# Attention stage: a second copy of the softmax exponentials in the offsets' PSUM bank, read by the Vector engine's message products, with new cross-engine waits

A Trainium2 kernel in raw Bass, reviewed for correctness before it was run.

## The reference

~~~python
import numpy as np
import jax
import jax.numpy as jnp
def _softmax(x, axis=-1):
    return jax.nn.softmax(x, axis=axis)
def _gelu(x):
    return jax.nn.gelu(x, approximate=True)
def _silu(x):
    return jax.nn.silu(x)
def _sigmoid(x):
    return jax.nn.sigmoid(x)
def _layernorm(x, axis=-1, eps=1e-05):
    m = jnp.mean(x, axis=axis, keepdims=True)
    v = jnp.var(x, axis=axis, keepdims=True)
    return (x - m) / jnp.sqrt(v + eps)
def _scatter_add(tgt, idx, src, axis=0):
    return tgt.at[idx].add(src)
def _segment_sum(src, seg, n):
    return jax.ops.segment_sum(src, seg, n)
kernel_name = 'mk_gnn_ffn_d2_gnn_r32_84ba40'
def setup_inputs(seed: int=0):
    np.random.seed(seed)
    _w = jnp.asarray
    def _rec_inputs():
        import jax
        import jax.numpy as jnp
        _gk = jax.random.key(seed)
        x = -0.0002117 + 1 * jax.random.normal(jax.random.fold_in(_gk, 1), (3125, 256), jnp.float32)
        src = jax.random.randint(jax.random.fold_in(_gk, 2), (50000,), 0, 3125, jnp.int32)
        dst = jax.random.randint(jax.random.fold_in(_gk, 3), (50000,), 0, 3125, jnp.int32)
        _o = jnp.argsort(dst, stable=True)
        src = src[_o]
        dst = dst[_o]
        edge_attr_3 = -1.09012e-05 + 0.99985 * jax.random.normal(jax.random.fold_in(_gk, 12), (50000, 3), jnp.float32)
        edge_weight = jax.random.uniform(jax.random.fold_in(_gk, 14), (50000,), jnp.float32, 0.0, 1)
        return (x, src, dst, edge_attr_3, edge_weight)
    x, src, dst, edge_attr_3, edge_weight = _rec_inputs()
    def _L0_gnn_setup():
        import jax, jax.numpy as jnp
        import numpy as np
        N_NODES = 3125
        key = jax.random.key(seed)
        k = jax.random.split(key, 7)
        N, E, F_IN, F_OUT = (N_NODES, 100000, 256, 256)
        stdv = 1.0 / np.sqrt(F_OUT)
        return {'x': jax.random.normal(k[0], (N, F_IN), dtype=jnp.float32), 'edge_row': jax.random.randint(k[1], (E,), 0, N, dtype=jnp.int32), 'edge_col': jax.random.randint(k[2], (E,), 0, N, dtype=jnp.int32), 'edge_val': jax.random.uniform(k[3], (E,), dtype=jnp.float32), 'weight': jax.random.uniform(k[4], (F_IN, F_OUT), dtype=jnp.float32, minval=-stdv, maxval=stdv), 'learnable_diag': 0.01 * jax.random.normal(k[5], (F_IN,), dtype=jnp.float32), 'bias': jax.random.uniform(k[6], (F_OUT,), dtype=jnp.float32, minval=-stdv, maxval=stdv)}
    _L0_gnn_all = _L0_gnn_setup()
    _L0_gnn_in = {k: v for k, v in _L0_gnn_all.items() if k in ('weight', 'learnable_diag', 'bias')}
    del _L0_gnn_all
    def _L0_ffn_setup():
        import jax, jax.numpy as jnp
        import numpy as np
        B, S, H, F, E, K = (8, 128, 256, 512, 16, 2)
        EPS = 1e-05
        key = jax.random.key(seed)
        ks = jax.random.split(key, 9)
        sc = 0.02
        return {'x': jax.random.normal(ks[0], (B, S, H), dtype=jnp.float32), 'gate_w': jax.random.normal(ks[1], (H, E), dtype=jnp.float32) * sc, 'gate_b': jnp.zeros((E,), dtype=jnp.float32), 'w1': jax.random.normal(ks[2], (E, H, F), dtype=jnp.float32) * sc, 'b1': jnp.zeros((E, F), dtype=jnp.float32), 'w2': jax.random.normal(ks[3], (E, F, H), dtype=jnp.float32) * sc, 'b2': jnp.zeros((E, H), dtype=jnp.float32), 'gamma': jnp.ones((H,), dtype=jnp.float32), 'beta': jnp.zeros((H,), dtype=jnp.float32)}
    _L0_ffn_all = _L0_ffn_setup()
    _L0_ffn_in = {k: v for k, v in _L0_ffn_all.items() if k in ('gate_w', 'gate_b', 'w1', 'b1', 'w2', 'b2', 'gamma', 'beta')}
    del _L0_ffn_all
    def _L1_gnn_setup():
        import jax, jax.numpy as jnp
        import numpy as np
        N = 50000
        E = 12500
        IN = 256
        H = 8
        D = 32
        EF = 3
        key = jax.random.key(seed)
        ks = jax.random.split(key, 8)
        x = jax.random.normal(ks[0], (N, IN), dtype=jnp.float32)
        edge_index = jax.random.randint(ks[1], (2, E), 0, N, dtype=jnp.int64)
        edge_attr = jax.random.normal(ks[2], (E, EF), dtype=jnp.float32)
        W = jax.random.normal(ks[3], (H * D, IN), dtype=jnp.float32) * np.float32(np.sqrt(2.0 / (IN + H * D)))
        a_src = jax.random.normal(ks[4], (H, D), dtype=jnp.float32) * np.float32(np.sqrt(2.0 / (H + D)))
        a_dst = jax.random.normal(ks[5], (H, D), dtype=jnp.float32) * np.float32(np.sqrt(2.0 / (H + D)))
        edge_W = jax.random.normal(ks[6], (H * D, EF), dtype=jnp.float32) * np.float32(np.sqrt(2.0 / (EF + H * D)))
        edge_b = jnp.zeros((H * D,), dtype=jnp.float32)
        bias = jnp.zeros((H * D,), dtype=jnp.float32)
        return {'x': x, 'W': W, 'a_src': a_src, 'a_dst': a_dst, 'edge_W': edge_W, 'edge_b': edge_b, 'bias': bias, 'edge_attr': edge_attr, 'edge_index': edge_index}
    _L1_gnn_all = _L1_gnn_setup()
    _L1_gnn_in = {k: v for k, v in _L1_gnn_all.items() if k in ('W', 'a_src', 'a_dst', 'edge_W', 'edge_b', 'bias')}
    del _L1_gnn_all
    def _L1_ffn_setup():
        import jax, jax.numpy as jnp
        import numpy as np
        C = 256
        HID = 1024
        E = 8
        TEMP = 1.0
        key = jax.random.key(seed)
        ks = jax.random.split(key, 7)
        x = jax.random.normal(ks[0], (8, 512, C), dtype=jnp.float32)
        W1 = jax.random.normal(ks[1], (C, HID), dtype=jnp.float32) * 0.02
        b1 = jnp.zeros((HID,), dtype=jnp.float32)
        Wg = jax.random.normal(ks[2], (HID, E), dtype=jnp.float32) * 0.02
        bg = jnp.zeros((E,), dtype=jnp.float32)
        Wd = jax.random.normal(ks[3], (E, HID, C), dtype=jnp.float32) * 0.02
        bd = jnp.zeros((E, C), dtype=jnp.float32)
        return {'x': x, 'W1': W1, 'b1': b1, 'Wg': Wg, 'bg': bg, 'Wd': Wd, 'bd': bd}
    _L1_ffn_all = _L1_ffn_setup()
    _L1_ffn_in = {k: v for k, v in _L1_ffn_all.items() if k in ('W1', 'b1', 'Wg', 'bg', 'Wd', 'bd')}
    del _L1_ffn_all
    return {'x': x, 'src': src, 'dst': dst, 'edge_attr_3': edge_attr_3, 'edge_weight': edge_weight, 'L0_gnn_weight': _L0_gnn_in['weight'], 'L0_gnn_learnable_diag': _L0_gnn_in['learnable_diag'], 'L0_gnn_bias': _L0_gnn_in['bias'], 'L0_ffn_gate_w': _L0_ffn_in['gate_w'], 'L0_ffn_gate_b': _L0_ffn_in['gate_b'], 'L0_ffn_w1': _L0_ffn_in['w1'], 'L0_ffn_b1': _L0_ffn_in['b1'], 'L0_ffn_w2': _L0_ffn_in['w2'], 'L0_ffn_b2': _L0_ffn_in['b2'], 'L0_ffn_gamma': _L0_ffn_in['gamma'], 'L0_ffn_beta': _L0_ffn_in['beta'], 'L1_gnn_W': _L1_gnn_in['W'], 'L1_gnn_a_src': _L1_gnn_in['a_src'], 'L1_gnn_a_dst': _L1_gnn_in['a_dst'], 'L1_gnn_edge_W': _L1_gnn_in['edge_W'], 'L1_gnn_edge_b': _L1_gnn_in['edge_b'], 'L1_gnn_bias': _L1_gnn_in['bias'], 'L1_ffn_W1': _L1_ffn_in['W1'], 'L1_ffn_b1': _L1_ffn_in['b1'], 'L1_ffn_Wg': _L1_ffn_in['Wg'], 'L1_ffn_bg': _L1_ffn_in['bg'], 'L1_ffn_Wd': _L1_ffn_in['Wd'], 'L1_ffn_bd': _L1_ffn_in['bd']}
def reference(x, src, dst, edge_attr_3, edge_weight, L0_gnn_weight, L0_gnn_learnable_diag, L0_gnn_bias, L0_ffn_gate_w, L0_ffn_gate_b, L0_ffn_w1, L0_ffn_b1, L0_ffn_w2, L0_ffn_b2, L0_ffn_gamma, L0_ffn_beta, L1_gnn_W, L1_gnn_a_src, L1_gnn_a_dst, L1_gnn_edge_W, L1_gnn_edge_b, L1_gnn_bias, L1_ffn_W1, L1_ffn_b1, L1_ffn_Wg, L1_ffn_bg, L1_ffn_Wd, L1_ffn_bd):
    import jax
    import jax.numpy as jnp
    def _L0_gnn_ref(x, edge_row, edge_col, edge_val, weight, learnable_diag, bias):
        import jax, jax.numpy as jnp
        import numpy as np
        N_NODES = 3125
        gathered = edge_val[:, None] * x[edge_col]
        e1 = jax.ops.segment_sum(gathered, edge_row, num_segments=N_NODES)
        e2 = e1 * (learnable_diag + 1.0)
        e4 = x - e2
        out = e4 @ weight + bias
        return out
    def _L0_ffn_ref(x, gate_w, gate_b, w1, b1, w2, b2, gamma, beta):
        import jax, jax.numpy as jnp
        import numpy as np
        B, S, H, F, E, K = (8, 128, 256, 512, 16, 2)
        EPS = 1e-05
        gate_logits = x @ gate_w + gate_b
        topk_vals, topk_idx = jax.lax.top_k(gate_logits, K)
        topk_w = jax.nn.softmax(topk_vals, axis=-1)
        h = jax.nn.relu(jnp.einsum('bsh,ehf->bsef', x, w1) + b1)
        expert_out = jnp.einsum('bsef,efh->bseh', h, w2) + b2
        sel = jnp.take_along_axis(expert_out, topk_idx[:, :, :, None], axis=2)
        moe = jnp.sum(topk_w[..., None] * sel, axis=2)
        y = x + moe
        mu = jnp.mean(y, axis=-1, keepdims=True)
        var = jnp.var(y, axis=-1, keepdims=True)
        return (y - mu) / jnp.sqrt(var + EPS) * gamma + beta
    def _L1_gnn_ref(x, W, a_src, a_dst, edge_W, edge_b, bias, edge_attr, edge_index):
        import jax, jax.numpy as jnp
        import numpy as np
        N = 50000
        E = 12500
        IN = 256
        H = 8
        D = 32
        EF = 3
        n = x.shape[0]
        h = (x @ W.T).reshape(n, H, D)
        src, dst = (edge_index[0], edge_index[1])
        h_src = h[src]
        h_dst = h[dst]
        alpha = jnp.einsum('ehd,hd->eh', h_src, a_src) + jnp.einsum('ehd,hd->eh', h_dst, a_dst)
        enc = jax.nn.relu(edge_attr @ edge_W.T + edge_b).reshape(-1, H, D)
        alpha = alpha + jnp.sum(enc * h_dst, axis=-1)
        alpha = jnp.where(alpha >= 0, alpha, 0.2 * alpha)
        amax = jax.ops.segment_max(alpha, dst, num_segments=n)
        ex = jnp.exp(alpha - amax[dst])
        denom = jax.ops.segment_sum(ex, dst, num_segments=n)
        attn = ex / jnp.maximum(denom[dst], 1e-10)
        out = jax.ops.segment_sum(h_src * attn[..., None], dst, num_segments=n)
        return out.reshape(n, H * D) + bias
    def _L1_ffn_ref(x, W1, b1, Wg, bg, Wd, bd):
        import jax, jax.numpy as jnp
        import numpy as np
        C = 256
        HID = 1024
        E = 8
        TEMP = 1.0
        orig_shape = x.shape
        xf = x.reshape(-1, orig_shape[-1])
        H = jax.nn.gelu(xf @ W1 + b1, approximate=False)
        probs = jax.nn.softmax((H @ Wg + bg) / TEMP, axis=-1)
        assign = jnp.argmax(probs, axis=-1)
        out = jnp.zeros_like(xf)
        for e in range(Wd.shape[0]):
            y = H @ Wd[e] + bd[e]
            sel = (assign == e)[:, None]
            out = out + jnp.where(sel, probs[:, e:e + 1] * y, 0.0)
        return out.reshape(orig_shape)
    edge_index = jnp.stack([src, dst])
    x = x + _L0_gnn_ref(_layernorm(x, axis=-1), src, dst, edge_weight, L0_gnn_weight, L0_gnn_learnable_diag, L0_gnn_bias)
    x = x + _L0_ffn_ref(_layernorm(x, axis=-1)[None], L0_ffn_gate_w, L0_ffn_gate_b, L0_ffn_w1, L0_ffn_b1, L0_ffn_w2, L0_ffn_b2, L0_ffn_gamma, L0_ffn_beta)[0]
    x = x + _L1_gnn_ref(_layernorm(x, axis=-1), L1_gnn_W, L1_gnn_a_src, L1_gnn_a_dst, L1_gnn_edge_W, L1_gnn_edge_b, L1_gnn_bias, edge_attr_3, edge_index)
    x = x + _L1_ffn_ref(_layernorm(x, axis=-1)[None], L1_ffn_W1, L1_ffn_b1, L1_ffn_Wg, L1_ffn_bg, L1_ffn_Wd, L1_ffn_bd)[0]
    return x
_drawn_inputs = setup_inputs
def setup_inputs(seed=0):
    import zlib
    import numpy as np
    out = dict(_drawn_inputs(seed))
    spreads = {'L0_ffn_gate_b': (0.0, 0.317),
     'L0_ffn_b1': (0.0, 0.8),
     'L0_ffn_b2': (0.0, 0.297),
     'L0_ffn_gamma': (1.0, 0.2),
     'L0_ffn_beta': (0.0, 0.1),
     'L1_gnn_edge_b': (0.0, 0.371),
     'L1_gnn_bias': (0.0, 0.1),
     'L1_ffn_b1': (0.0, 0.8),
     'L1_ffn_bg': (0.0, 0.8),
     'L1_ffn_bd': (0.0, 0.8)}
    factors = {'L0_gnn_learnable_diag': 6.414, 'L1_ffn_W1': 7.327, 'L1_ffn_Wg': 7.704, 'L1_ffn_Wd': 8.0}
    for name, (base, spread) in spreads.items():
        noise = np.random.default_rng([zlib.crc32(name.encode()), seed]).standard_normal(out[name].shape)
        drawn = base * np.exp(spread * noise) if base else spread * noise
        out[name] = jnp.asarray(drawn.astype(out[name].dtype))
    for name, factor in factors.items():
        out[name] = (out[name] * factor).astype(out[name].dtype)
    return out
~~~

## The kernel before

This version passed the check below.

Parts that the change does not touch are left out, as marked.

~~~python
import concourse.bass as bass
from concourse import mybir
from concourse.alu_op_type import AluOpType as ALU
from contextlib import ExitStack, contextmanager
F32 = mybir.dt.float32
I32 = mybir.dt.int32
BF16 = mybir.dt.bfloat16
ACT = mybir.ActivationFunctionType
AX = mybir.AxisListType.X
P = 128
N = 3125
C = 256
KC = C // P
NT = (N + P - 1) // P
NPAD = NT * P
E = 50000
EP, EJ = 125, 400
EW = EP // 16 * 16
G = 4
GE = G * P
NG = (E + NT * (GE - 1)) // GE
UE, GU, UQ = 2 * P, 2, G // 2
NU = (E + NT * (UE - 1)) // UE
NUG = (NU + GU - 1) // GU
assert NU == NUG * GU
H, D = 8, 32
# ... lines 27 to 31 left out
EPS = 1e-5
RW = C + 4
DUMP = E + GE
BG = 4
NB = (NUG + BG - 1) // BG
BC, BU = BG * G, BG * GU
ET = 2 * G * P + P
ZROW = NPAD
BIG = 2.0 ** 100
# ... lines 41 to 54 left out
class Pool_:
    def __init__(self, nc, ctx, tag):
        self.nc, self.ctx, self.tag = nc, ctx, tag
    def sb(self, name, shape, dt=F32):
        return self.ctx.enter_context(self.nc.sbuf_tensor(f"{self.tag}_{name}", shape, dt))
    def ps(self, name, shape, dt=F32):
        return self.ctx.enter_context(self.nc.psum_tensor(f"{self.tag}_{name}", shape, dt))
    def sem(self, name):
        sem = self.nc.alloc_semaphore(f"{self.tag}_{name}")
# ... lines 64 to 66 left out
def reuse_semaphores(nc):
    nc.clear_and_free_semaphores(list(spent))
    spent.clear()
    nc.all_engine_barrier()
def bc(ap, at, n):
    shape = list(ap.shape)
    ap = ap.unsqueeze(at)
# ... lines 74 to 100 left out
def window_ends(link, V, total_ps, w, size):
    K = NT
# ... lines 103 to 112 left out
def window_columns(link, V, cst, w, size, window, wide):
    K = NT
# ... lines 115 to 128 left out
def plan_edges(nc, a, A, cst, ek, rec1, tab1, mtab, mask, seen, buckets, starts, gbs, ewz, x, s_x, mean, scale, unsorted, dump):
    K = NT
# ... lines 131 to 153 left out
    with nc.Block() as block:
# ... lines 155 to 204 left out
        def _(dve):
# ... lines 206 to 247 left out
            window_ends(link, V, total_ps[0], w, GE)
            window_columns(link, V, cst, w, GE, cst["ip"][:, 0:1], wide[0]).then_inc(s_wide, 1)
            dve.wait_ge(s_sums, 2)
            dve.wait_ge(s_wide, 1)
            window_ends(link, V, total_ps[1], w, UE)
            window_columns(link, V, cst, w, UE, cst["ip"][:, 0:1], wide[1]).then_inc(s_wide, 1)
            dve.wait_ge(s_wide, 2)
            window_columns(link, V, cst, w, UE, later[:, 0:1], wide[2]).then_inc(s_wide, 1)
            dve.wait_ge(s_row, 1)
            window_rows(link, V, row_ps[0], buckets[0], starts[0], gbs[0][0:1, :], NG, 2 * P)
# ... lines 258 to 264 left out
        def _(pe):
# ... lines 266 to 282 left out
            for k, (to, at, rows) in enumerate(((0, 0, NG), (1, 0, P), (1, P, NU - P))):
                pe.wait_ge(s_wide, k + 1)
                for m in range(2):
                    last = nc.tensor.transpose(row_ps[to][:, m * 2 * P + at:m * 2 * P + at + rows], wide[k][0:rows, m, :],
# ... lines 287 to 404 left out
def message_rows(nc, a, A, cst, n, tab1, starts, buckets, gbs, dump, mtab, etab, segtab, ix1, penn, wts, s_w1, s_wts,
                 x, mean, scale, agg):
    H8 = H
    RO, RL, ES, SR = 4, 7, 8, 3 * BG
# ... lines 409 to 450 left out
    with nc.Block() as block:
        @block.sync
        def _(sp):
# ... lines 454 to 496 left out
            for k in range(2):
                sp.wait_ge(s_segst[k], 16 * ((NB - k + 1) // 2))
        @block.vector
        def _(dve):
# ... lines 501 to 533 left out
            def hots(g):
# ... lines 535 to 537 left out
                V.tensor_tensor(et[g % ES][:, 0:G * P].rearrange("p (q d) -> p q d", q=G), bc(cst["iota"][:], 1, G),
                                bc(rows[:, g % SR, :, 1], 2, P), ALU.is_equal).then_inc(s_hot, 1)
            def messages(g):
                dve.wait_ge(s_mm, g + 1)
                if g >= RS:
                    dve.wait_ge(s_free[g % RS], 16 * G * (g // RS))
                V.tensor_tensor(rw[g % RS][:, :, 0:C], p_m[g % 2][:], bc(rows[:, g % SR, :, 6], 2, C), ALU.mult).then_inc(s_rw, 1)
            def segments(t):
                w = len(groups(t)) * G * H8
# ... lines 547 to 553 left out
            def counts(t):
                w = len(groups(t)) * G
                dve.wait_ge(s_cnt, t + 1)
                V.tensor_scalar(penn[:, t * BC:t * BC + w], p_cnt[:, 0:w], -1.0, BIG, ALU.add, ALU.mult).then_inc(s_penn, 1)
            def own_rows():
                V.tensor_tensor(shift[:], mean[:], scale[:], ALU.mult).then_inc(s_shift, 1)
# ... lines 560 to 608 left out
        def _(pe):
            T = nc.tensor
# ... lines 611 to 682 left out
        def _(act):
            S = nc.scalar
# ... lines 685 to 692 left out
            def replicate(t):
# ... lines 694 to 697 left out
                if t:
                    act.wait_ge(s_line, t)
                S.copy(prep[:, 0:w, :], bc(flat(t)[:, :, 1], 2, H8)).then_inc(s_prep, 1)
                act.wait_ge(s_fields, t + 1)
                if t >= 2:
                    act.wait_ge(s_rct, BG * (t - 1))
                S.copy(rcb[t % 2][:, 0:w, 0:3 * PF].rearrange("p c (i f) -> p c i f", f=PF),
                       bc(fields[t % 2][:, 0:w, :], 2, 3)).then_inc(s_rcb, 1)
            def ids(g):
                if g % BG == 0:
# ... lines 708 to 759 left out
TB = 5
TURNS = NT // TB
HW = H * (D + 1)
HR = C + H
HN = C + H
HP = C + 2 * H
PF = 10
def row_broadcast(sp, to, vec, sem):
    sp.dma_start(to, vec.unsqueeze(0).broadcast_to([P] + list(vec.shape))).then_inc(sem, 16)
SMALL = 9
# ... lines 770 to 809 left out
def nodes0(nc, a, cst, wts, s_wts, x, n, agg, ntab, logits):
# ... lines 811 to 819 left out
    AHEAD, BEHIND = 2, 8
    with nc.Block() as block:
# ... lines 822 to 830 left out
        def _(dve):
# ... lines 832 to 849 left out
            def take(c):
                dve.wait_ge(s_l, (c + 1) * TB)
                V.tensor_tensor(logits[:, c * TB:(c + 1) * TB, :], p_l[:, 0:TB * E0].rearrange("p (t e) -> p t e", e=E0),
                                bc(wts["bg"][:], 1, TB), ALU.add).then_inc(s_took, 1)
            dve.wait_ge(s_wts, 16 * SMALL)
            link(V.tensor_scalar(wts["dg"][:], wts["dg"][:], 1.0, None, ALU.add))
# ... lines 856 to 870 left out
        def _(pe):
            T = nc.tensor
# ... lines 873 to 917 left out
        def _(act):
            S = nc.scalar
# ... lines 920 to 939 left out
def gate(nc, tag, cst, logits, K, keys, weights):
    ranks = len(weights)
    with ExitStack() as ctx:
# ... lines 943 to 946 left out
        with nc.Block() as block:
            @block.vector
            def _(dve):
# ... lines 950 to 967 left out
                else:
                    V.tensor_tensor(logits[:], logits[:], bc(top[0][:], 2, K), ALU.subtract).then_inc(s_arg, 1)
                    dve.wait_ge(s_exp, 1)
                    link(V.tensor_reduce(weights[0], logits[:], AX, ALU.add))
                    link(V.reciprocal(weights[0], weights[0]))
            @block.scalar
            def _(act):
                act.wait_ge(s_arg, 1)
                to = top[1] if ranks == 2 else logits
                nc.scalar.activation(to[:], to[:], ACT.Exp).then_inc(s_exp, 1)
def route(nc, a, cst, keys, ranks, K, S, experts, gather_at, scatter_at, first_load=None):
    J = ranks * NT
# ... lines 980 to 987 left out
    JP = 5
    PARTS = J // JP
# ... lines 990 to 993 left out
    with nc.Block() as block:
# ... lines 995 to 1005 left out
        def _(dve):
# ... lines 1007 to 1031 left out
            for i in range(PARTS):
# ... lines 1033 to 1037 left out
                link(V.tensor_scalar(to[:, :, 2, :], to[:, :, 0, :], cst["ip"][:, 0:1], None, ALU.mult))
                V.tensor_tensor(hot[i % 2][:], bc(cst["iota"][:], 1, JP), bc(lane[:, js], 2, P), ALU.is_equal).then_inc(s_hot, 1)
            link(V.tensor_tensor(cmp, bc(cst["iota"][0:1, 0:S], 2, K), bc(ends[0:1], 1, S), ALU.is_ge))
            link(V.tensor_reduce(gbf[:], cmp, AX, ALU.add))
# ... lines 1042 to 1063 left out
def run_experts(nc, a, cst, tiles, count, experts, gather_at, scatter_at, rows_table, w1, b1t, FC, w2, b2, func, ytable,
                ready, extra):
    RS = 3
    two, slots = range(2), range(RS)
    HB = (FC * P + 511) // 512
# ... lines 1069 to 1072 left out
    s_turned, s_xt, s_hidden, s_ht, s_y, s_ys, s_go, s_own1, s_bias, s_own2 = (
        a.sem(m) for m in ("turned", "xt", "hidden", "ht", "y", "ys", "go", "own1", "bias", "own2"))
    s_rows, s_out = ([a.sem(f"{m}{s}") for s in slots] for m in ("rows", "out"))
    own1, own2 = a.sb("own1", [P, KC, FC * P]), a.sb("own2", [P, FC, C])
    bias = [a.sb(f"bias{s}", [P, FC]) for s in two]
    s_extra = a.sem("extra")
    with nc.Block() as block:
        @block.gpsimd
        def _(pool):
            def gather(t):
                if t >= RS:
                    pool.wait_ge(s_turned, t - RS + 1)
                    pool.sem_inc(s_go, 1)
                nc.gpsimd.indirect_dma_start(
                    rows[t % RS][:], None, rows_table,
                    bass.IndirectOffsetOnAxis(ap=gather_at[:, t:t + 1], axis=0)).then_inc(s_rows[t % RS], 16)
            def scatter(t):
                pool.wait_ge(s_ys, t + 1)
                pool.sem_inc(s_go, 1)
                to = bass.IndirectOffsetOnAxis(ap=scatter_at[:, t:t + 1], axis=0)
                nc.gpsimd.indirect_dma_start(ytable, to, ys[t % RS][:], None).then_inc(s_out[t % RS], 16)
# ... lines 1094 to 1104 left out
        def _(dve):
            V = nc.vector
# ... lines 1107 to 1143 left out
        def _(pe):
            T = nc.tensor
# ... lines 1146 to 1182 left out
        def _(act):
            S = nc.scalar
# ... lines 1185 to 1204 left out
def last_experts(nc, a, cst, tiles, experts, gather_at, scatter_at, table, w2, b2, out, s_w2, s_old):
    RS, YS = 6, 3
# ... lines 1207 to 1210 left out
    turned, y = [a.ps(f"turned{s}", [P, FC1, P]) for s in two], [a.ps(f"y{s}", [P, 512]) for s in two]
    s_turned, s_ht, s_y, s_ys, s_go, s_own2, s_part = (a.sem(m) for m in ("turned", "ht", "y", "ys", "go", "own2", "part"))
    s_rows, s_out = ([a.sem(f"{m}{s}") for s in range(k)] for m, k in (("rows", RS), ("out", YS)))
    with nc.Block() as block:
        @block.gpsimd
        def _(pool):
            def gather(t):
                if t >= RS:
                    pool.wait_ge(s_ys, t - RS + 1)
                    pool.sem_inc(s_go, 1)
                nc.gpsimd.indirect_dma_start(
                    rows[t % RS][:], None, table,
                    bass.IndirectOffsetOnAxis(ap=gather_at[:, t:t + 1], axis=0)).then_inc(s_rows[t % RS], 16)
            def scatter(t):
                pool.wait_ge(s_ys, t + 1)
                pool.sem_inc(s_go, 1)
                nc.gpsimd.indirect_dma_start(
                    out, bass.IndirectOffsetOnAxis(ap=scatter_at[:, t:t + 1], axis=0), ys[t % YS][:], None,
# ... lines 1229 to 1241 left out
        def _(dve):
            V = nc.vector
# ... lines 1244 to 1273 left out
        def _(pe):
            T = nc.tensor
# ... lines 1276 to 1299 left out
        def _(act):
            S = nc.scalar
# ... lines 1302 to 1310 left out
def nodes1(nc, a, cst, A, wts, s_wts, x, n_table, ytable, wt, hparts, hdram, acc):
    two = range(2)
    got = [[a.sb(f"got{r}{c}", [P, TB, C])[:] for c in range(TURNS)] for r in two]
    got.append([acc[:, c * TB:(c + 1) * TB, 0:C] for c in range(TURNS)])
    n2 = [a.sb(f"n2{s}", [P, TB, C]) for s in two]
    w, av, minus = a.sb("w", [P, KC, HP]), a.sb("av", [P, 2, C]), a.sb("minus", [P, P], BF16)
# ... lines 1317 to 1328 left out
    with nc.Block() as block:
# ... lines 1330 to 1350 left out
        def _(dve):
# ... lines 1352 to 1379 left out
            for k, to in ((0, w[:, :, H + C:HP]), (1, w[:, :, 0:H])):
                link(V.tensor_tensor(tmp[:], w[:, :, H:H + C], bc(av[:, k, :], 1, KC), ALU.mult))
                link(V.tensor_reduce(to, tmp[:].rearrange("p k (h d) -> p k h d", d=D), AX, ALU.add))
            dve.sem_inc(s_wa, 1)
# ... lines 1384 to 1392 left out
        def _(pe):
            T = nc.tensor
# ... lines 1395 to 1442 left out
        def _(act):
            S = nc.scalar
# ... lines 1445 to 1470 left out
            def clear(i):
                S.copy(acc[:, i, :], none[:]).then_inc(s_clear, 1)
            act.wait_ge(s_pw, 1)
            S.copy(w[:, :, H:H + C], p_w[:]).then_inc(s_w, 1)
# ... lines 1475 to 1498 left out
def ffn0(nc, cst, A, wts, s_w1, x, ntab, logits, wt):
    ytab = nc.dram_tensor("ytab0", (2 * NPAD + S0 * P, C), F32, kind="Internal").ap()
# ... lines 1501 to 1532 left out
HT = F1 + C + 1
CT = 4
CTURNS = (NT + CT - 1) // CT
def hidden1(nc, a, cst, A, x, acc, front):
# ... lines 1537 to 1551 left out
    s_store, s_bi, s_back, s_hr = (a.sem(m) for m in ("store", "bi", "back", "hr"))
    s_kept = [a.sem(f"kept{s}") for s in range(RS)]
    def tiles(c):
        return range(c * CT, min(c * CT + CT, NT))
    def wide(c):
        return len(tiles(c)) * P
    with nc.Block() as block:
        @block.sync
        def _(sp):
# ... lines 1561 to 1573 left out
            def store_units(m):
                lo, hi, at = tiles(m // 2)[0], tiles(m // 2)[-1] + 1, m % 2 * half * P
                sp.wait_ge(s_hr, (m + 1) * half)
                sp.dma_start(table[lo * P:hi * P, at:at + half * P].rearrange("(t p) f -> p t f", p=P),
                             hr[m % RS][:, 0:hi - lo, :]).then_inc(s_kept[m % RS], 16)
            store_x(0)
            store_x(1)
# ... lines 1581 to 1586 left out
            for k in range(RS):
                sp.wait_ge(s_kept[k], 16 * ((2 * CTURNS - k + RS - 1) // RS))
        @block.vector
        def _(dve):
            link, V = Chain(dve, s_chain), nc.vector
            sums = acc[:].rearrange("p t (h d) -> p t h d", d=D + 1)
            def node(i):
                to = part[i % 2]
                link(V.tensor_tensor(to[:].rearrange("p (h d) -> p h d", d=D), sums[:, i, :, 0:D],
                                     bc(den[:, i, :], 2, D), ALU.mult))
                link(V.tensor_tensor(to[:], to[:], bi[:], ALU.add))
                link(V.tensor_tensor(x[:, i, :], x[:, i, :], to[:], ALU.add))
# ... lines 1599 to 1605 left out
            def units_back(j):
                c, m, f = j // FC1, j // half, j % half
                dve.wait_ge(s_back, j + 1)
                if f == 0 and m >= RS:
                    dve.wait_ge(s_kept[m % RS], 16 * (m // RS))
                V.tensor_copy(hr[m % RS][:, 0:len(tiles(c)), f * P:(f + 1) * P],
                              p_r[j % 2][:, 0:wide(c)].rearrange("p (t m) -> p t m", m=P)).then_inc(s_hr, 1)
            link(V.tensor_scalar(den[:], sums[:, :, :, D], 1e-10, None, ALU.max))
            link(V.reciprocal(den[:], den[:]))
# ... lines 1615 to 1631 left out
            dve.wait_ge(s_l, CTURNS)
            link(V.tensor_tensor(logits[:], p_l[:, 0:NT * E1].rearrange("p (t e) -> p t e", e=E1), bc(bg[:], 1, NT), ALU.add))
        @block.tensor
        def _(pe):
            T = nc.tensor
# ... lines 1637 to 1644 left out
            def hidden(j):
# ... lines 1646 to 1649 left out
                for k in range(KC):
                    last = T.matmul(p_h[j % 2][:, 0:wide(c)], w1[:, k, f * P:(f + 1) * P], xt[c % 2][:, k, 0:wide(c)],
                                    start=(k == 0), stop=(k == KC - 1))
                last.then_inc(s_h, 1)
# ... lines 1654 to 1661 left out
            def gates(j):
                c, f = j // FC1, j % FC1
                pe.wait_ge(s_ht, j + 1)
                if f == 0 and c:
                    pe.wait_ge(s_flip, c)
                T.matmul(p_g[0:E1, 0:wide(c)], wg[:, f, :], ht[j % 2][:, 0:wide(c)], start=(f == 0),
                         stop=(f == FC1 - 1)).then_inc(s_g, 1)
            def back(c):
# ... lines 1670 to 1692 left out
        def _(act):
            S = nc.scalar
# ... lines 1695 to 1700 left out
            def units(j):
                c, f = j // FC1, j % FC1
                act.wait_ge(s_h, j + 1)
                if j >= 2:
                    act.wait_ge(s_back, j - 1)
                    act.wait_ge(s_g, j - 1)
                S.activation(ht[j % 2][:, 0:wide(c)], p_h[j % 2][:, 0:wide(c)], ACT.Gelu, bias=b1t[:, f:f + 1]).then_inc(s_ht, 1)
            def flips(c):
                act.wait_ge(s_g, (c + 1) * FC1)
                if c >= 2:
                    act.wait_ge(s_l, c - 1)
                S.copy(flip[c % 2][:, 0:wide(c)], p_g[0:E1, 0:wide(c)]).then_inc(s_flip, 1)
            act.wait_ge(s_b1, 1)
            S.copy(b1t[:], p_l[:, 0:FC1]).then_inc(s_bt, 1)
# ... lines 1715 to 1735 left out
def attention(nc, a, cst, etab, segtab, ewz, ix1, penn, gb, keep, hparts, hdram, acc, spare):
    RS, SE, TS = 12, 10, 4
    two = range(2)
    LAG = 7
    BK = BU + 1
    ids, turns = a.sb("ids", [P, NU + 1]), a.sb("turns", [P, H * BK + 1], BF16)
    tops, ahead = (a.sb(m, [P, H, BK], BF16) for m in ("tops", "ahead"))
    hz = [a.sb(f"hz{s}", [P, ET], BF16) for s in range(SE)]
    seg = [a.sb(f"seg{s}", [P, 2, P], BF16) for s in two]
    hot = [a.sb(f"hot{s}", [P, G, P]) for s in two]
    rows = a.sb("rows", [P, RS, G, HR])
    enc = [a.sb(f"enc{s}", [P, G, C]) for s in two]
    al = [a.sb(f"al{s}", [P, BC, H]) for s in two]
    run, back = a.sb("run", [P, P]), a.sb("back", [P, P], BF16)
    cand = a.sb("cand", [P, BC, H])
    ntop = [a.sb(f"ntop{s}", [P, H, BK], BF16) for s in two]
    fall = [a.sb(f"fall{s}", [P, H]) for s in two]
    total = [a.sb(f"total{s}", [P, HW])[:] for s in two] + [lent[:, 0:HW] for lent in spare]
    ex = [a.sb(f"ex{s}", [P, BC, H]) for s in two]
    msg = [a.sb(f"msg{s}", [P, G, HW]) for s in two]
    p_h = a.ps("p_h", [P, G, C])
    p_z = a.ps("p_z", [P, G, C])
    p_acc = [a.ps(f"p_acc{s}", [P, 512]) for s in two]
    p_adst = a.ps("p_adst", [P, 512])
    p_top = a.ps("p_top", [P, 512])
    p_line, p_back, a_top, a_edge = (p_top[:, k * P:(k + 1) * P] for k in range(4))
    (s_z, s_enc, s_h, s_prod, s_red, s_adst, s_al, s_line, s_chain, s_rb, s_back, s_backc, s_top, s_new, s_fall, s_edge,
     s_dif, s_ex, s_msg, s_wide, s_acc, s_add, s_go, s_weight, s_kept) = (a.sem(m) for m in (
         "z", "enc", "h", "prod", "red", "adst", "al", "line", "chain", "rb", "back", "backc", "top", "new", "fall", "edge",
         "dif", "ex", "msg", "wide", "acc", "add", "go", "weight", "kept"))
    s_rows, s_hz, s_seg = ([a.sem(f"{m}{s}") for s in range(k)] for m, k in (("rows", RS), ("hz", SE), ("seg", 2)))
    def groups(t):
        return range(t * BG, min(t * BG + BG, NUG))
    def hot_of(g, q):
        return hz[g % SE][:, q * P:(q + 1) * P]
    def hott_of(g, q):
        return hz[g % SE][:, (G + q) * P:(G + q + 1) * P]
    with nc.Block() as block:
        @block.sync
        def _(sp):
            for g in range(NUG):
                t = g // BG
                if g % BG == 0:
                    w = len(groups(t)) * G * H
                    if t >= 2:
                        sp.wait_ge(s_rb, t - 1)
                    sp.dma_start(seg[t % 2][0:w], segtab[t, 0:w]).then_inc(s_seg[t % 2], 16)
                if g >= SE:
                    sp.wait_ge(s_wide, g - SE + 1)
                    sp.wait_ge(s_edge, (g - SE) // BG + 1)
                sp.dma_start(hz[g % SE][:], etab[g]).then_inc(s_hz[g % SE], 16)
        @block.gpsimd
        def _(pool):
            for g in range(NUG):
                if g >= RS:
                    pool.wait_ge(s_msg, g - RS + 1)
                for q in range(G):
                    nc.gpsimd.indirect_dma_start(
# ... lines 1794 to 1796 left out
        def _(pe):
            T = nc.tensor
            own = {}
            def own_tiles(g):
                own[g] = []
                for u in range(g * GU, (g + 1) * GU):
                    b = pe.value_load(gb[0:1, u:u + 1], min_val=0, max_val=NT - 1)
                    own[g].append(hparts[:, bass.ds(b, 1), :, :].rearrange("p a k c -> p (a k) c"))
            def encoders(g):
                pe.wait_ge(s_hz[g % SE], 16 * (g // SE + 1))
                if g:
                    pe.wait_ge(s_enc, g)
                for i in range(G // 2):
                    last = T.matmul(p_z[:, 2 * i:2 * i + 2, :], hz[g % SE][:, 2 * G * P:ET], ewz[:, 2 * i:2 * i + 2, :],
                                    start=True, stop=True)
                last.then_inc(s_z, 1)
            def destinations(g):
                if g:
                    pe.wait_ge(s_prod, g)
                for q in range(G):
                    for k in range(3):
                        last = T.matmul(p_h[:, q, :], hott_of(g, q), own[g][q // UQ][:, k, H:HN], start=(k == 0), stop=(k == 2))
                last.then_inc(s_h, 1)
            def offsets(g):
                if g >= BG:
                    pe.wait_ge(s_al, g // BG)
                for q in range(G):
                    c = g % BG * G + q
                    for k in range(3):
                        last = T.matmul(p_adst[:, c * H:(c + 1) * H], hott_of(g, q), own[g][q // UQ][:, k, 0:H],
                                        start=(k == 0), stop=(k == 2))
                last.then_inc(s_adst, 1)
            def line(t):
                w = len(groups(t)) * G * H
                pe.wait_ge(s_al, t + 1)
                T.transpose(p_line[0:w, 0:P], al[t % 2][:].rearrange("p c h -> p (c h)")[:, 0:w],
                            cst["ident"][:]).then_inc(s_line, 1)
            def turn_back(t):
                w = len(groups(t)) * G * H
                pe.wait_ge(s_rb, t + 1)
                T.transpose(p_back[:, 0:w], run[0:w, :], cst["ident"][0:w, 0:w]).then_inc(s_back, 1)
            def tops(t):
                pe.wait_ge(s_backc, t + 1)
                for g in groups(t):
                    for q in range(G):
                        c = g % BG * G + q
                        last = T.matmul(a_top[:, c * H:(c + 1) * H], hot_of(g, q), back[:, c * H:(c + 1) * H],
                                        start=True, stop=True)
                last.then_inc(s_top, 1)
            def edge_tops(t):
                pe.wait_ge(s_new, t + 1)
# ... lines 1848 to 1853 left out
            def sums(g):
                pe.wait_ge(s_msg, g + 1)
                pe.wait_ge(s_wide, g + 1)
                pe.wait_ge(s_weight, g + 1)
                for u in range(g * GU, (g + 1) * GU):
                    if u >= 2:
                        pe.wait_ge(s_add, u - 1)
                    for r in range(UQ):
                        q = u % GU * UQ + r
                        last = T.matmul(p_acc[u % 2][:, 0:HW], hot[g % 2][:, q, :], msg[g % 2][:, q, :],
                                        start=(r == 0), stop=(r == UQ - 1))
                    last.then_inc(s_acc, 1)
            own_tiles(0)
            encoders(0)
            destinations(0)
            for s in range(NUG + LAG + 3):
                t, j = s // BG, s % BG
                if j == 0 and 0 < t <= NB:
                    line(t - 1)
                if j == 1 and 0 < t <= NB:
                    tops(t - 1)
                if s < NUG:
                    offsets(s)
                if s + 1 < NUG:
                    own_tiles(s + 1)
                    encoders(s + 1)
                    destinations(s + 1)
                if j == 0 and 0 < t <= NB:
                    turn_back(t - 1)
                if j == 1 and 0 < t <= NB:
                    edge_tops(t - 1)
                if 0 <= s - LAG - 1 < NUG:
                    sums(s - LAG - 1)
        @block.scalar
        def _(act):
            S = nc.scalar
            def encodings(g):
                act.wait_ge(s_z, g + 1)
                if g >= 2:
                    act.wait_ge(s_red, g - 1)
                S.activation(enc[g % 2][:], p_z[:], ACT.Relu).then_inc(s_enc, 1)
            def weights(g):
                t, j = g // BG, g % BG
                if j == 0:
                    act.wait_ge(s_ex, t + 1)
                if g >= 2:
                    act.wait_ge(s_acc, (g - 1) * GU)
                S.copy(msg[g % 2][:].rearrange("p q (h d) -> p q h d", d=D + 1)[:, :, :, D:D + 1],
                       ex[t % 2][:, j * G:(j + 1) * G, :].unsqueeze(3)).then_inc(s_weight, 1)
            def widen(g):
                act.wait_ge(s_hz[g % SE], 16 * (g // SE + 1))
                if g >= 2:
                    act.wait_ge(s_acc, (g - 1) * GU)
                S.copy(hot[g % 2][:], hz[g % SE][:, 0:G * P].rearrange("p (q d) -> p q d", q=G)).then_inc(s_wide, 1)
            def copy_back(t):
                w = len(groups(t)) * G * H
                act.wait_ge(s_back, t + 1)
                S.copy(back[:, 0:w], p_back[:, 0:w]).then_inc(s_backc, 1)
            def falls(t):
                act.wait_ge(s_new, t + 1)
                S.activation(fall[t % 2][:], fall[t % 2][:], ACT.Exp).then_inc(s_fall, 1)
            def keep_totals(g):
                for u in range(g * GU, (g + 1) * GU):
                    b = act.value_load(gb[0:1, u:u + 1], min_val=0, max_val=NT - 1)
                    act.wait_ge(s_add, u + 1)
                    if u:
                        act.wait_ge(s_kept, u)
                    S.copy(acc[:, bass.ds(b, 1), :].rearrange("p a c -> p (a c)"), total[u % TS][:]).then_inc(s_kept, 1)
            def exponents(t):
                w = len(groups(t)) * G
                act.wait_ge(s_dif, t + 1)
                S.activation(ex[t % 2][:, 0:w], al[t % 2][:, 0:w], ACT.Exp).then_inc(s_ex, 1)
            encodings(0)
            widen(0)
            for s in range(NUG + LAG + 3):
                t, j = s // BG, s % BG
                if 0 <= s - LAG - 3 < NUG:
                    keep_totals(s - LAG - 3)
                if s + 1 < NUG:
                    encodings(s + 1)
                if j == 0 and 0 < t <= NB:
                    copy_back(t - 1)
                if j == 1 and 0 < t <= NB:
                    falls(t - 1)
                if j == 2 and 0 < t <= NB:
                    exponents(t - 1)
                if 0 <= s - LAG < NUG:
                    weights(s - LAG)
                if 0 < s - LAG < NUG:
                    widen(s - LAG)
            act.wait_ge(s_kept, NU)
        @block.vector
        def _(dve):
            link, V = Chain(dve, s_chain), nc.vector
            def same_windows():
                link(V.memset(ids[:], 1.0))
                link(V.tensor_copy(ids[:, 1:NU + 1], keep[:]))
                link(V.tensor_tensor(keep[:], ids[:, 1:NU + 1], ids[:, 0:NU], ALU.is_equal))
            def products(g):
# ... lines 1953 to 1956 left out
                dve.wait_ge(s_prod, g + 1)
                V.tensor_reduce(al[t % 2][:, j * G:(j + 1) * G, :].rearrange("p q h -> p (q h)"),
                                e[:].rearrange("p q (h d) -> p (q h) d", h=H), AX, ALU.add).then_inc(s_red, 1)
            def alphas(t):
                gs = groups(t)
                w, at = len(gs) * G, slice(gs[0] % RS, gs[0] % RS + len(gs))
                to = al[t % 2][:, 0:w]
                dve.wait_ge(s_red, gs[-1] + 1)
                dve.wait_ge(s_adst, gs[-1] + 1)
                link(V.tensor_tensor(to, to, p_adst[:, 0:w * H].rearrange("p (c h) -> p c h", h=H), ALU.add))
                for g in gs:
                    dve.wait_ge(s_rows[g % RS], 16 * G * (g // RS + 1))
# ... lines 1969 to 1976 left out
            def maxima(t):
                gs = groups(t)
                n, w = len(gs) * GU, len(gs) * G
                top, of = ntop[t % 2], turns[:, 0:H * BK].rearrange("p (h k) -> p h k", k=BK)
                link(V.tensor_scalar(of[:, :, 1:n + 1], bc(keep[:, t * BU:t * BU + n], 1, H), -1.0, 2.0 * BIG, ALU.add, ALU.mult))
                if n < BU:
                    link(V.memset(of[:, :, n + 1], -2.0 * BIG))
                dve.wait_ge(s_top, t + 1)
                link(V.tensor_tensor(cand[:, 0:w], a_top[:, 0:w * H].rearrange("p (c h) -> p c h", h=H),
                                     bc(penn[:, t * BC:t * BC + w], 2, H), ALU.add))
                link(V.tensor_reduce(tops[:, :, 1:n + 1].rearrange("p h u -> p u h"),
                                     cand[:, 0:w].rearrange("p (u q) h -> p u h q", q=UQ), AX, ALU.max))
                link(V.tensor_tensor_scan(ahead[:].rearrange("p h k -> p (h k)"), turns[:, 0:H * BK],
                                          tops[:].rearrange("p h k -> p (h k)"), 0.0, ALU.add, ALU.max))
                link(V.tensor_tensor_scan(top[:].rearrange("p h k -> p (h k)")[:, ::-1], turns[:, 1:H * BK + 1][:, ::-1],
                                          ahead[:].rearrange("p h k -> p (h k)")[:, ::-1], 0.0, ALU.add, ALU.max))
                link(V.scalar_tensor_tensor(fall[t % 2][:], tops[:, :, 0], turns[:, 1:2], top[:, :, 1], ALU.add,
                                            ALU.subtract))
                V.tensor_copy(tops[:, :, 0], top[:, :, n]).then_inc(s_new, 1)
                dve.wait_ge(s_new, t + 1)
            def differences(t):
                w = len(groups(t)) * G
                dve.wait_ge(s_edge, t + 1)
                V.tensor_tensor(al[t % 2][:, 0:w], al[t % 2][:, 0:w], a_edge[:, 0:w * H].rearrange("p (c h) -> p c h", h=H),
                                ALU.subtract).then_inc(s_dif, 1)
            def messages(g):
                t, j = g // BG, g % BG
                dve.wait_ge(s_ex, t + 1)
                if g >= 2:
                    dve.wait_ge(s_acc, (g - 1) * GU)
                V.tensor_tensor(msg[g % 2][:].rearrange("p q (h d) -> p q h d", d=D + 1)[:, :, :, 0:D],
                                rows[:, g % RS, :, 0:C].rearrange("p q (h d) -> p q h d", d=D),
                                bc(ex[t % 2][:, j * G:(j + 1) * G, :], 3, D), ALU.mult).then_inc(s_msg, 1)
            def gathered(u):
                t, j = u // BU, u % BU
                last, to = total[(u - 1) % TS], total[u % TS]
                if u >= TS:
                    dve.wait_ge(s_kept, u - TS + 1)
                if j == 0:
                    dve.wait_ge(s_fall, t + 1)
                    link(V.tensor_tensor(to[:].rearrange("p (h d) -> p h d", d=D + 1),
                                         last[:].rearrange("p (h d) -> p h d", d=D + 1), bc(fall[t % 2][:], 2, D + 1), ALU.mult))
                    dve.wait_ge(s_acc, u + 1)
                    V.tensor_tensor(to[:], to[:], p_acc[u % 2][:, 0:HW], ALU.add).then_inc(s_add, 1)
                else:
                    dve.wait_ge(s_acc, u + 1)
                    V.scalar_tensor_tensor(to[:], last[:], keep[:, u:u + 1], p_acc[u % 2][:, 0:HW], ALU.mult,
                                           ALU.add).then_inc(s_add, 1)
                dve.wait_ge(s_add, u + 1)
            same_windows()
            link(V.memset(tops[:], -BIG))
            link(V.memset(turns[:], -2.0 * BIG))
            link(V.memset(total[TS - 1][:], 0.0))
            for s in range(NUG + LAG + 3):
                t, j = s // BG, s % BG
                if s < NUG:
                    products(s)
                if j == 0 and 0 < t <= NB:
                    segments(t - 1)
                if j == 1 and 0 < t <= NB:
                    maxima(t - 1)
                if j == 2 and 0 < t <= NB:
                    differences(t - 1)
                if 0 <= s - LAG - 2 < NUG:
                    for u in range((s - LAG - 2) * GU, (s - LAG - 1) * GU):
                        gathered(u)
                if 0 <= s - LAG < NUG:
                    messages(s - LAG)
                if s < NUG and (j == BG - 1 or s == NUG - 1):
                    alphas(t)
def build(nc, A, out):
    spent.clear()
    with ExitStack() as ctx:
# ... lines 2050 to 2058 left out
        tab1 = nc.dram_tensor("tab1", (E + GE, 8), F32, kind="Internal").ap()
        mtab = nc.dram_tensor("mtab", (DUMP + 3 * BG * GE, RW), F32, kind="Internal").ap()
        ntab = nc.dram_tensor("ntab", (NPAD, C), F32, kind="Internal").ap()
        hdram = nc.dram_tensor("hdram", (NPAD + P, HR), F32, kind="Internal").ap()
        etab = nc.dram_tensor("etab", (NUG, P, ET), BF16, kind="Internal").ap()
        segtab = nc.dram_tensor("segtab", (NB, P, 2, P), BF16, kind="Internal").ap()
        x = top.sb("x", [P, NT, C])
        with ExitStack() as cx:
# ... lines 2067 to 2103 left out
            reuse_semaphores(nc)
            acc = Pool_(nc, cx, "sum").sb("acc", [P, NT, HW])
            with ExitStack() as c0:
                hparts = Pool_(nc, c0, "heads").sb("parts", [P, NT, 3, HN], BF16)
                with ExitStack() as c1:
                    nodes1(nc, Pool_(nc, c1, "upd1"), cst, A, wts, s_wts, x, ntab, ytab, wt, hparts, hdram, acc)
                with ExitStack() as c1:
                    attention(nc, Pool_(nc, c1, "att"), cst, etab, segtab, ewz, ix1, penn, gb[1], buckets[1], hparts, hdram, acc,
                              [wts["wn"][:].rearrange("p k c -> p (k c)"), wts["gabe"][:].rearrange("p r c -> p (r c)")])
            reuse_semaphores(nc)
            f = Pool_(nc, cx, "ffn1")
            front = dict(wt=f.sb("wt", [P, NT]), w2=f.sb("w2", [P, E1, FC1, C]), b2b=f.sb("b2b", [P, E1, C]),
                         logits=f.sb("logits", [P, NT, E1]), s_w2=f.sem("w2"),
                         table=nc.dram_tensor("htab", (NPAD, HT), F32, kind="Internal").ap())
            with ExitStack() as c0:
                hidden1(nc, Pool_(nc, c0, "hid1"), cst, A, x, acc, front)
            ffn1(nc, cst, out, front)
_INS = ['x', 'src', 'dst', 'edge_attr_3', 'edge_weight', 'L0_gnn_weight', 'L0_gnn_learnable_diag', 'L0_gnn_bias',
# ... lines 2122 to 2124 left out
_OUT = ((N, C), 'float32')
def kernel(**inputs):
# ... lines 2127 to 2131 left out
    for name in _INS:
        a = np.ascontiguousarray(inputs[name])
        arrays[f"in_{name}"] = a
        args[name] = nc.dram_tensor(f"in_{name}", a.shape, mybir.dt.from_np(a.dtype), kind="ExternalInput").ap()
    out = nc.dram_tensor("out_dram", _OUT[0], F32, kind="ExternalOutput").ap()
# ... lines 2137 to 2140 left out
~~~

## The change

The exponentials of each four-group block are now computed twice on the Scalar engine: once into spare columns of the `p_adst` PSUM bank for the Vector engine's `messages`, and once into the SBUF tile `ex` for the Scalar engine's own `weights`. The message product then reads one operand from SBUF and one from PSUM. Because the bank is also written by the offset matmuls and read by `alphas`, extra waits on `s_adst`, `s_ex` and `s_msg` make the three engines take turns on it. A new semaphore, `s_exc`, signals that the SBUF copy is ready.

~~~diff
--- before.py
+++ after.py
@@ -1757,13 +1757,14 @@
     p_z = a.ps("p_z", [P, G, C])
     p_acc = [a.ps(f"p_acc{s}", [P, 512]) for s in two]
     p_adst = a.ps("p_adst", [P, 512])
     p_top = a.ps("p_top", [P, 512])
+    p_ex = [p_adst[:, (s + 1) * BC * H:(s + 2) * BC * H].rearrange("p (c h) -> p c h", h=H) for s in two]
     p_line, p_back, a_top, a_edge = (p_top[:, k * P:(k + 1) * P] for k in range(4))
     (s_z, s_enc, s_h, s_prod, s_red, s_adst, s_al, s_line, s_chain, s_rb, s_back, s_backc, s_top, s_new, s_fall, s_edge,
-     s_dif, s_ex, s_msg, s_wide, s_acc, s_add, s_go, s_weight, s_kept) = (a.sem(m) for m in (
+     s_dif, s_ex, s_exc, s_msg, s_wide, s_acc, s_add, s_go, s_weight, s_kept) = (a.sem(m) for m in (
          "z", "enc", "h", "prod", "red", "adst", "al", "line", "chain", "rb", "back", "backc", "top", "new", "fall", "edge",
-         "dif", "ex", "msg", "wide", "acc", "add", "go", "weight", "kept"))
+         "dif", "ex", "exc", "msg", "wide", "acc", "add", "go", "weight", "kept"))
     s_rows, s_hz, s_seg = ([a.sem(f"{m}{s}") for s in range(k)] for m, k in (("rows", RS), ("hz", SE), ("seg", 2)))
     def groups(t):
         return range(t * BG, min(t * BG + BG, NUG))
     def hot_of(g, q):
@@ -1819,8 +1820,12 @@
                 last.then_inc(s_h, 1)
             def offsets(g):
                 if g >= BG:
                     pe.wait_ge(s_al, g // BG)
+                if g == LAG:
+                    pe.wait_ge(s_ex, 1)
+                if g > LAG:
+                    pe.wait_ge(s_msg, g - LAG)
                 for q in range(G):
                     c = g % BG * G + q
                     for k in range(3):
                         last = T.matmul(p_adst[:, c * H:(c + 1) * H], hott_of(g, q), own[g][q // UQ][:, k, 0:H],
@@ -1894,9 +1899,9 @@
                 S.activation(enc[g % 2][:], p_z[:], ACT.Relu).then_inc(s_enc, 1)
             def weights(g):
                 t, j = g // BG, g % BG
                 if j == 0:
-                    act.wait_ge(s_ex, t + 1)
+                    act.wait_ge(s_exc, t + 1)
                 if g >= 2:
                     act.wait_ge(s_acc, (g - 1) * GU)
                 S.copy(msg[g % 2][:].rearrange("p q (h d) -> p q h d", d=D + 1)[:, :, :, D:D + 1],
                        ex[t % 2][:, j * G:(j + 1) * G, :].unsqueeze(3)).then_inc(s_weight, 1)
@@ -1921,9 +1926,11 @@
                     S.copy(acc[:, bass.ds(b, 1), :].rearrange("p a c -> p (a c)"), total[u % TS][:]).then_inc(s_kept, 1)
             def exponents(t):
                 w = len(groups(t)) * G
                 act.wait_ge(s_dif, t + 1)
-                S.activation(ex[t % 2][:, 0:w], al[t % 2][:, 0:w], ACT.Exp).then_inc(s_ex, 1)
+                act.wait_ge(s_adst, min((t + 1) * BG + 3, NUG))
+                S.activation(p_ex[t % 2][:, 0:w], al[t % 2][:, 0:w], ACT.Exp).then_inc(s_ex, 1)
+                S.activation(ex[t % 2][:, 0:w], al[t % 2][:, 0:w], ACT.Exp).then_inc(s_exc, 1)
             encodings(0)
             widen(0)
             for s in range(NUG + LAG + 3):
                 t, j = s // BG, s % BG
@@ -2000,14 +2007,15 @@
                 V.tensor_tensor(al[t % 2][:, 0:w], al[t % 2][:, 0:w], a_edge[:, 0:w * H].rearrange("p (c h) -> p c h", h=H),
                                 ALU.subtract).then_inc(s_dif, 1)
             def messages(g):
                 t, j = g // BG, g % BG
-                dve.wait_ge(s_ex, t + 1)
+                dve.wait_ge(s_ex, min((g + LAG - 2) // BG, NB))
+                dve.wait_ge(s_adst, min(g + LAG + 1, NUG))
                 if g >= 2:
                     dve.wait_ge(s_acc, (g - 1) * GU)
                 V.tensor_tensor(msg[g % 2][:].rearrange("p q (h d) -> p q h d", d=D + 1)[:, :, :, 0:D],
                                 rows[:, g % RS, :, 0:C].rearrange("p q (h d) -> p q h d", d=D),
-                                bc(ex[t % 2][:, j * G:(j + 1) * G, :], 3, D), ALU.mult).then_inc(s_msg, 1)
+                                bc(p_ex[t % 2][:, j * G:(j + 1) * G, :], 3, D), ALU.mult).then_inc(s_msg, 1)
             def gathered(u):
                 t, j = u // BU, u % BU
                 last, to = total[(u - 1) % TS], total[u % TS]
                 if u >= TS:
~~~

## The check

The check is the build for the chip, then a run in the instruction-level simulator with its race detector on. The run must end, and the outputs must be finite and agree with the reference within bounds. The ways it can end:

A. it passes
B. a data race: two accesses to the same memory (SBUF, PSUM or DRAM) that nothing orders, a PSUM bank conflict among them
C. a semaphore race: a wait that different increments can meet, or an increment or clear that is not ordered with a wait and can change what the wait sees
D. deadlock or hang: instructions wait on each other for ever, whether the build finds the cycle, the simulator stops, or the run times out
E. NaN or inf turns up in an output or on the way
F. wrong values: finite, but they differ from the reference by more than the check allows
G. a read of memory that was never written or still holds another tile's data, or an access out of bounds
H. the build refuses the kernel: no space, an operand or instruction that the hardware rules do not allow, or a check of the builder such as low-precision accumulation
I. the chip stops the program with an error

## The review, before the run

Sizes: NU = 220, NUG = 110, NB = 28, BC·H = 128, LAG = 7. `p_ex` takes columns 128:256 and 256:384 of `p_adst`, which is one bank of 512 fp32. The PSUM page of the Trainium skill makes any two engines in the same bank and quadrant a collision, disjoint columns included. So PE, ACT and DVE must be ordered at every step.

**Offsets against messages.** `messages(g)` runs at DVE step g+7 and waits `s_adst >= min(g + LAG + 1, NUG)`, so `offsets(g+7)` is done. `offsets(g+8)` waits `s_msg >= g+1`. They strictly alternate.

**Exponents against offsets.**
- `exponents(t)` waits `s_adst >= 4t+7`, so `offsets(4t+6)` is done.
- `offsets(4t+7)` waits for `messages(4t-1)`, which waits `s_ex >= (4t+4)//4 = t+1`.
- For t = 0, the `g == LAG` branch waits `s_ex >= 1`. Closed.

**Exponents against messages.**
- `offsets(4t+6)` waited for `messages(4t-2)`, so `exponents(t)` falls after it.
- `messages(4t-1)` waits for `exponents(t)`. Closed in the steady state.
- Tail: `exponents(26)` waits only for 110 offsets, and `offsets(109)` covers only `messages(101)`. `messages(102)` is covered through `s_dif`: `differences(26)` follows it in the DVE queue.
- `exponents(27)` is likewise covered against `messages(105)` and `messages(106)` by `differences(27)`. These need in-order completion on DVE.

**Exponents against alphas.** `alphas(t)` follows `messages(4t-5)`, which waited for `exponents(t-1)`. `exponents(t)` follows `offsets(4t+6)`, which waited `s_al >= t+1`. The last, short `alphas(27)` has its PSUM read linked before `differences(26)`.

**`al`, the place that deserves least trust.** The second activation still reads `al[t % 2]` after `s_ex` has fired, and only ACT waits on `s_exc`. DVE next writes that buffer in `products(4t+8)`. That product needs `enc[(4t+8) % 2]`, so it must wait for `encodings(4t+8)`; its waits are in lines not shown. ACT issues those encodings at step 4t+7, after both activations of step 4t+6. ACT is a strict FIFO, so the encoding's completion implies the earlier read is done. The order holds, but by queue order and not by a direct wait.

**`ex`.** `weights` waits `s_exc >= t+1`, a correct same-engine wait. The rewrite two blocks later is behind `s_acc` from `sums`, which waited on `s_weight`.

**Deadlock.**
- `offsets(s)` needs DVE step s-1. That step needs `offsets(s-1)`, `sums(s-10)` from PE step s-2, and at most ACT step s-1.
- ACT's `exponents` at step s-1 needs `encoders(s)` (PE step s-1), `differences` (DVE step s-1, ahead of `messages`) and `offsets(s-1)`.
- All of these precede `offsets(s)` in PE order.
- Past step 109 the `min` clamps at NUG and NB keep every threshold reachable: 110 and 28.

**PSUM bits.** `start=True` matmuls clear written-bits over the bank but leave data, so `p_ex` survives later offsets. The old code already relied on this: each offset group starts after earlier columns were written, and `alphas` reads them all. ACT never writes inside an open k-loop group.

**Operands.** The DVE product has one PSUM input and one SBUF input. The ACT output is fp32. The broadcast shape is [P, 4, 8, 32], as before. The last block writes w = 8 columns, and `messages(108)` and `messages(109)` read 0:4 and 4:8. No unwritten reads.

**Numerics and semaphores.** Both activations compute the same Exp of the same input. Each counter has one producer engine. One extra semaphore is negligible.

Chances: A 74%, B 16%, C 2%, D 3%, E 1%, F 1%, G 1%, H 2%, I 0%.
Forecast: A

## The result

The version passed the check. It also gave the right result on a Trainium2 chip.

## An earlier try

An earlier version of this change failed with a data race:

~~~text
PsumBankConflict: PSUM bank conflict (core 0): Activation WRITE(att_p_adst) and the earlier PE WRITE(att_p_adst) both use PSUM bank 6, partitions 0-31, and nothing orders them: the earlier instruction is PE instruction #3641 and engine Activation is only synchronized with PE instructions through #3621. Two engines may not access one 2048-byte PSUM bank within the same 32-partition quadrant at the same time, reads included and whether or not their bytes overlap (here partitions 0-127 on PE and 0-127 on Activation): the bank is one single-ported RAM per partition and the hardware does not arbitrate. On trn2 the NEFF runs to completion and NRT reports TRAINIUM_NC_ERROR_TYPE_PSUM_COLLISION (NRT_EXEC_COMPLETED_WITH_ERR, code 1004), a colliding read can return corrupted data and a colliding Activation or DVE write is mostly dropped; measured for every pairing of a PE write, an Activation read or write and a DVE read or write in one block, clean across quadrants and across banks. Order the two with a semaphore wait, or put them on different banks. (neuron-cc's scheduler fences such pairs, in a pass concourse does not run; Tile serializes the accesses to each PSUM bank.)
[cut]
~~~

From that version to this one:

~~~diff
--- before.py
+++ after.py
@@ -1815,18 +1815,20 @@
                 if g:
                     pe.wait_ge(s_prod, g)
                 for q in range(G):
                     for k in range(3):
                         last = T.matmul(p_h[:, q, :], hott_of(g, q), own[g][q // UQ][:, k, H:HN], start=(k == 0), stop=(k == 2))
                 last.then_inc(s_h, 1)
             def offsets(g):
                 if g >= BG:
                     pe.wait_ge(s_al, g // BG)
+                if g == LAG:
+                    pe.wait_ge(s_ex, 1)
                 if g > LAG:
                     pe.wait_ge(s_msg, g - LAG)
                 for q in range(G):
                     c = g % BG * G + q
                     for k in range(3):
                         last = T.matmul(p_adst[:, c * H:(c + 1) * H], hott_of(g, q), own[g][q // UQ][:, k, 0:H],
                                         start=(k == 0), stop=(k == 2))
                 last.then_inc(s_adst, 1)
             def line(t):
~~~

## Which parts matter

Each of these was run through the same check:

- the change without its part at lines 1925 to 1925 (from `S.activation(ex[t % 2][:, 0:w], al[t % 2][:, 0:w], ACT.Exp).then_inc(s`) of the kernel before: read memory that it had not written, or went out of bounds ("RuntimeError: Attempt to read data for psum tensor att_p_adst (id: 45) accessed memory that's potentially conflicting with /   - upd1_p_less1 (line 61, ")
- the change without its part at lines 2004 to 2004 (from `dve.wait_ge(s_ex, t + 1)`) of the kernel before: failed with a data race ("PsumBankConflict: PSUM bank conflict (core 0): DVE READ(att_p_adst) and the earlier PE WRITE(att_p_adst) both use PSUM bank 6, partitions 0-31, and nothing orders them: the earlier instruction is PE instruction #3645 and engine DVE is only synchronized with PE instructions through #3633. Two engines may not access one 2048-byte PSUM bank within the same 32-partition quadrant at the same time, reads included and whether or not their bytes overlap (here partitions 0-127 on PE and 0-127 on DVE): the bank is one single-ported RAM per partition and the hardwa")

## Why

**The shared bank.** `p_ex` occupies columns 128:384 of `p_adst`, beside the offsets in columns 0:128. The tool message reports a conflict "whether or not their bytes overlap". Disjoint columns are therefore no protection, and PE, ACT and DVE must take strict turns on the bank.

**Steady turn-taking.**
- `messages(g)` waits `dve.wait_ge(s_adst, min(g + LAG + 1, NUG))`, so `offsets(g+7)` is finished.
- `offsets(g+8)` waits `pe.wait_ge(s_msg, g - LAG)`, which is g+1 there, so `messages(g)` is finished.
- `exponents(t)` waits `act.wait_ge(s_adst, min((t + 1) * BG + 3, NUG))`, so `offsets(4t+6)` is finished. That in turn waited for `messages(4t-2)`.
- `messages(4t-1)` waits `s_ex >= (4t+4)//4 = t+1`, so it comes after `exponents(t)`. `offsets(4t+7)` waits for `messages(4t-1)` and so comes later still.

The run with the part at line 2004 left out restores `dve.wait_ge(s_ex, t + 1)`. `messages` then has no edge to the offsets running at the same step. The result was "DVE READ(att_p_adst)" against an earlier PE write that nothing orders.

**The first block.** The chain from `exponents(t)` to `offsets(4t+7)` passes through `messages(4t-1)`. For t = 0 that is `messages(-1)`, which does not exist, and `if g > LAG` is false at g = 7. The two lines `if g == LAG:` and `pe.wait_ge(s_ex, 1)` supply the missing edge. The earlier try differs only by lacking them, and it failed with "Activation WRITE(att_p_adst) and the earlier PE WRITE(att_p_adst)".

**`alphas`.** It reads the bank after `s_adst >= 4t+4`. For t = 1 this means `offsets(7)` is finished, and that waited for `exponents(0)`. For t from 2 to 26, `messages(4t-5)` has already waited `s_ex >= t`. The last, `alphas(27)`, runs at step 109, before `messages(103)`, and belongs to the tail. Up to t = 25, `exponents(t)` needs `offsets(4t+6)`, which waited `s_al >= t+1`.

**The tail.** The waits clamp at 110 and 28. `exponents(26)` is kept behind `messages(102)` and `alphas(27)` only because `differences(26)` follows both in the DVE queue and raises `s_dif`.

**Deadlock.** In DVE order at step 4t+10, `differences(t+1)` stands before `messages(4t+3)`, which waits for `exponents(t+1)`. `exponents(t+1)` needs that difference and `offsets(4t+10)`. `offsets(4t+10)` itself waits for `messages(4t+2)`, one DVE step earlier, and for `s_al >= t+2`, which stands for `alphas(t+1)`, earlier still. With `differences` placed after `messages`, the two would wait on each other (not run).

**Two copies.** The activation into `p_ex` raises `s_ex` for DVE. The one into `ex` raises `s_exc` for `weights`. In the run with line 1925 left out nothing writes `p_ex`, and a read of `att_p_adst` was refused as "potentially conflicting" with an earlier tensor. That version also never increments `s_exc`, but the read failed first.

**Values.** `start=True` clears written-bits over the bank and leaves data, so exponentials survive later offsets. ACT writes only between finished offset groups. The product takes one PSUM input and one SBUF input.

**Not settled.** The run for line 2004 removes both new DVE waits together, so it does not show each is needed alone. The `s_adst` wait in `exponents`, the `s_msg` wait in `offsets` and the `s_exc` wait in `weights` were not removed singly (not run). The second activation reads `al` after `s_ex` fires. Its order before the next `products` into that buffer goes through the ACT queue and lines left out above.

## On a chip

The version also gave the right result on a Trainium2 chip, so a bank collision that damages values did not show there. The tool message says such a collision on trn2 gives code 1004, possibly corrupted reads and mostly dropped writes. The PSUM page of the Trainium skill adds that reads near the edge of an overlap can be wrong without the error, so one good run covers the timings it met, and the waits in the code carry the rest.

## The review in hindsight

The forecast was right. The deciding step was "For t = 0, the `g == LAG` branch waits `s_ex >= 1`. Closed." The earlier try, which lacks just that branch, failed with an Activation-against-PE conflict on the same bank. The step "`offsets(g+8)` waits `s_msg >= g+1`. They strictly alternate" is matched by the run at line 2004, which raced once the DVE half of the alternation was gone.

One real gap: "`alphas(t)` follows `messages(4t-5)`" names `messages(-1)` for t = 1, so the stated edge does not exist in that trip. The order still holds, because `dve.wait_ge(s_adst, gs[-1] + 1)` asks for 8, hence `offsets(7)`, which waited for `exponents(0)`. This is the same kind of start-of-loop hole that the review did catch for offsets.

The review placed least trust in `al`. None of the failing runs shown touched it; all three failed on `att_p_adst`.

## What to carry to other kernels

When a new buffer goes into a PSUM bank that other engines use, order every pair of engines whose accesses share a quadrant of that bank, disjoint columns included. Where an ordering runs through a chain of trips, evaluate it at the first and last trips: an edge that passes through trip -1 is missing, and unless another chain of waits covers that trip it needs its own wait, as the earlier try showed. When a reader moves to a new place, order it against every other engine that touches the same bank and quadrant, beyond the producer of its data: its waits must cover their earlier accesses, and their later ones must wait for it.
